# A change to a kernel

A Trainium2 kernel in Tile for eight cores. Each change is traced through the code before it is run; then its result is given, and at the end why.

## The inputs

From the reference program:

~~~python
kernel_name = 'mk_seq_preln_d1_jaxref_r4_333e51'
~~~

The reference program's inputs, by name, type and shape, before any split over the cores:

~~~text
L0_attn_u: bfloat16 [8, 1024, 256]
L0_attn_W_in: bfloat16 [2088, 256]
L0_attn_conv_w: bfloat16 [544, 1, 4]
L0_attn_conv_b: bfloat16 [544]
L0_attn_dt_bias: bfloat16 [8]
L0_attn_A_log: bfloat16 [8]
L0_attn_D_param: bfloat16 [8]
L0_attn_ln_gamma: bfloat16 [512]
L0_attn_ln_beta: bfloat16 [512]
L0_attn_W_gate: bfloat16 [512, 512]
L0_attn_b_gate: bfloat16 [512]
L0_attn_W_out: bfloat16 [256, 1024]
L0_ffn_W_fc: bfloat16 [1024, 256]
L0_ffn_ln_w: bfloat16 [1024]
L0_ffn_ln_b: bfloat16 [1024]
L0_ffn_W_proj: bfloat16 [256, 1024]
~~~

## The kernel

This version passes the check below.

~~~python
import contextlib
import concourse.bass as bass
from concourse import mybir
from concourse.kernels.custom_comms.operand import get_peer_info
from concourse.libnrt import ArmIdentity
BF = mybir.dt.bfloat16
F32 = mybir.dt.float32
ALU = mybir.AluOpType
AF = mybir.ActivationFunctionType
P = 128
T = 1024
NT = 8
D = 256
DI = 512
H = 8
N = 16
HID = 1024
PIECES = (2, 2, 1, 1, 1, 1)
def input_shard_spec():
    return {"L0_attn_u": (("core_a", "core_b", "hbm"), None, None)}
def kernel(tc, ins, outs):
    nc = tc.nc
    V, S, G, PE, SP = nc.vector, nc.scalar, nc.gpsimd, nc.tensor, nc.sync
    MM = PE.matmul
    u = ins["L0_attn_u"]
    W_in = ins["L0_attn_W_in"]
    conv_w = ins["L0_attn_conv_w"]
    conv_b = ins["L0_attn_conv_b"]
    out = outs[0]
    X = mybir.AxisListType.X
    with contextlib.ExitStack() as es:
        per = es.enter_context(tc.sbuf_pool(name="per", bufs=1))
        wk = es.enter_context(tc.sbuf_pool(name="wk", bufs=2))
        psm = es.enter_context(tc.psum_pool(name="psm", bufs=1))
        early = contextlib.ExitStack()
        pa = early.enter_context(tc.sbuf_pool(name="pa", bufs=1))
        wk3 = early.enter_context(tc.sbuf_pool(name="wk3", bufs=3))
        BANKS = {"g": 2, "x": 2, "y": 2, "s": 1, "t": 1}
        def bank(shape, dt, tag):
            return psm.tile(shape, dt, name=tag, bufs=BANKS[tag])
        def pt(name, shape, dt=BF):
            return per.tile(shape, dt, name=name)
        def pe_(name, shape, dt=BF):
            return pa.tile(shape, dt, name=name)
        def row(ap1d):
            return ap1d.unsqueeze(0).broadcast_to((P, ap1d.shape[0]))
        S.preload_act_table_set("natural_log_exp_and_others")
        U = pt("U", [P, NT, D])
        for q in range(4):
            SP.dma_start(out=U[:, q * 2:(q + 1) * 2, :], in_=u[0, q * 256:(q + 1) * 256, :].rearrange("(i p) d -> p i d", p=P))
        WbT = pe_("WbT", [P, 2, 48])
        SP.dma_start_transpose(out=WbT[:], in_=W_in[2040:2088, :])
        WxT = pe_("WxT", [P, 2, DI])
        SP.dma_start_transpose(out=WxT[:], in_=W_in[1536:2048, :])
        brow = pe_("brow", [P, 552])
        V.memset(brow[:].bitcast(F32), 0.0)
        S.dma_start(out=brow[0:1, 544:552], in_=ins["L0_attn_dt_bias"][:].unsqueeze(0))
        S.dma_start(out=brow[0:1, 0:544], in_=conv_b[:].unsqueeze(0))
        cwbc = pe_("cwbc", [P, 32, 4])
        S.dma_start(out=cwbc[:].rearrange("p c k -> p (c k)"), in_=row(conv_w[DI:DI + 32, 0, :].rearrange("c k -> (c k)")))
        alog = pt("alog", [P, H])
        S.dma_start(out=alog[:], in_=row(ins["L0_attn_A_log"][:]))
        cw = pe_("cw", [P, 4, 4])
        S.dma_start(out=cw[:], in_=conv_w[0:DI, 0, :].rearrange("(b p) k -> p b k", p=P))
        dpar = pt("dpar", [P, H])
        S.dma_start(out=dpar[:], in_=row(ins["L0_attn_D_param"][:]))
        WzT = pe_("WzT", [P, 2, 1024])
        SP.dma_start_transpose(out=WzT[:, :, DI:2 * DI], in_=W_in[DI:2 * DI, :])
        SP.dma_start_transpose(out=WzT[:, :, 0:DI], in_=W_in[0:DI, :])
        vr = pt("vr", [P, P])
        V.memset(vr[:].bitcast(F32), 0.0)
        r0 = 0
        for nm, n in (("L0_attn_ln_gamma", 4), ("L0_attn_ln_beta", 4), ("L0_attn_b_gate", 4), ("L0_ffn_ln_w", 8), ("L0_ffn_ln_b", 8)):
            SP.dma_start(out=vr[r0:r0 + n, :], in_=ins[nm][:].rearrange("(b p) -> b p", p=P))
            r0 += n
        WfT = pt("WfT", [P, 2, HID])
        SP.dma_start_transpose(out=WfT[:], in_=ins["L0_ffn_W_fc"][:, :])
        WpT = pt("WpT", [P, 8, D])
        SP.dma_start_transpose(out=WpT[:], in_=ins["L0_ffn_W_proj"][:, :])
        WgT = pt("WgT", [P, 4, DI])
        SP.dma_start_transpose(out=WgT[:], in_=ins["L0_attn_W_gate"][:, :])
        WoT = pt("WoT", [P, 8, D])
        SP.dma_start_transpose(out=WoT[:], in_=ins["L0_attn_W_out"][:, :])
        onesb = pt("onesb", [P, P])
        G.memset(onesb[:], 1.0)
        warm = bank([P, 4, P], F32, "g")
        for _ in range(20):
            MM(warm[:], onesb[:], onesb[:].unsqueeze(1).broadcast_to((P, 4, P)), start=True, stop=True)
        def keep_warm(n, tag):
            wt = bank([P, 4, P], F32, tag)
            for _ in range(n):
                MM(wt[:], onesb[:], onesb[:].unsqueeze(1).broadcast_to((P, 4, P)), start=True, stop=True)
        ident = pt("ident", [P, P])
        G.affine_select(ident[:], onesb[:], pattern=[[-1, P]], compare_op=ALU.is_equal, fill=0.0, base=0, channel_multiplier=1)
        epsb = pt("epsb", [P, 1], F32)
        G.memset(epsb[:], 1e-5)
        mhalf = pt("mhalf", [P, 4], F32)
        G.memset(mhalf[:], -0.5)
        zt = pt("zt", [P, 8])
        G.memset(zt[:].bitcast(F32), 0.0)
        onesf = pt("onesf", [P, P], F32)
        G.memset(onesf[:], 1.0)
        T80 = pe_("T80", [P, NT, 80])
        G.memset(T80[:].rearrange("p a b -> p (a b)").bitcast(F32), 0.0)
        tri = pe_("tri", [P, P], F32)
        G.affine_select(tri[:], onesf[:], pattern=[[1, P]], compare_op=ALU.is_ge, fill=0.0, base=0, channel_multiplier=-1)
        W4 = pe_("W4", [P, 2, 4, 32])
        hmask = pt("hmask", [P, H], F32)
        G.affine_select(hmask[:], onesf[:, 0:H], pattern=[[-N, H]], compare_op=ALU.is_ge, fill=0.0, base=0, channel_multiplier=1)
        G.affine_select(hmask[:], hmask[:], pattern=[[N, H]], compare_op=ALU.is_ge, fill=0.0, base=N - 1, channel_multiplier=-1)
        sel = []
        for nm, bases in (("selv", (0, 8)), ("selc", (64, 72))):
            parts = []
            for j, b0 in enumerate(bases):
                t = pt(f"{nm}{j}", [P, H], F32)
                G.affine_select(t[:], onesf[:, 0:H], pattern=[[-1, H]], compare_op=ALU.is_equal, fill=0.0, base=-b0, channel_multiplier=1)
                parts.append(t)
            G.tensor_tensor(parts[0][:], parts[0][:], parts[1][:], op=ALU.add)
            sel.append(parts[0])
        selv, selc = sel
        lsel = pt("lsel", [P, 2], F32)
        G.affine_select(lsel[:, 0:1], onesf[:, 0:1], pattern=[[0, 1]], compare_op=ALU.is_ge, fill=0.0, base=-64, channel_multiplier=1)
        G.affine_select(lsel[:, 1:2], onesf[:, 0:1], pattern=[[0, 1]], compare_op=ALU.is_ge, fill=0.0, base=15, channel_multiplier=-1)
        BC80 = pe_("BC80", [P, 2, NT, 80])
        G.memset(BC80[:].rearrange("p a b c -> p (a b c)").bitcast(F32), 0.0)
        bmask = pe_("bmask", [P, H, 64])
        G.tensor_copy(bmask[:], hmask[:].unsqueeze(2).broadcast_to((P, H, 64)))
        dI = pe_("dI", [P, H, P])
        G.tensor_tensor(dI[:], ident[:].unsqueeze(1).broadcast_to((P, H, P)), dpar[:].unsqueeze(2).broadcast_to((P, H, P)), op=ALU.mult)
        xnT = pe_("xnT", [P, 2, 3 + T])
        mv1 = pt("mv1", [P, NT, 2], F32)
        lv1 = pt("lv1", [P, NT], F32)
        rs1 = pt("rs1", [P, NT], F32)
        nm1 = pt("nm1", [P, 4], F32)
        xpT = pe_("xpT", [P, 4, 3 + T])
        mlpT = pt("mlpT", [P, 4, T])
        x0T = mlpT
        cwf = pe_("cwf", [P, 4, 4], F32)
        diag = pe_("diag", [P, 4, 4, P])
        c3 = lambda name, dt=F32: per.tile([P, NT, H], dt, name=name)
        def mkdiag(lo_, hi_):
            for j in range(lo_, hi_):
                (G if j >= 8 else V).tensor_scalar(diag[:, j // 4, j % 4, :], ident[:], cwf[:, j // 4, j % 4:j % 4 + 1], None, op0=ALU.mult)
        def proj(wcol, Wt, hf, tag):
            pp = bank([P, 512], F32, tag)
            for dk in range(2):
                MM(pp[:], Wt[:, dk, wcol:wcol + P], xnT[:, dk, 3 + hf * 512:3 + (hf + 1) * 512], start=(dk == 0), stop=(dk == 1))
            return pp
        def xevac(b, hf, pp):
            dst = xpT[:, b, 3 + hf * 512:3 + (hf + 1) * 512]
            if b >= 1:
                V.tensor_copy(dst, pp[:])
                return
            with tc.issue_after(lins.ins):
                S.copy(dst, pp[:])
        man = contextlib.ExitStack()
        man.enter_context(tc.manual_schedule(engines={mybir.EngineType.DVE, mybir.EngineType.Activation}))
        V.memset(xnT[:, :, 0:3], 0.0)
        V.memset(xpT[:, :, 0:3], 0.0)
        aneg = per.tile([P, H], F32, name="aneg")
        xns = []
        def stats(i):
            st = wk.tile([P, 6], F32, name="bnst", bufs=4)
            V.bn_stats(st[:], U[:, i, :])
            return st
        def lnexp(sl_):
            S.activation(lv1[:, sl_], mv1[:, sl_, 1], AF.Ln, bias=epsb[:])
            S.activation(rs1[:, sl_], lv1[:, sl_], AF.Exp, scale=-0.5)
        def norm_act(i):
            xn = wk.tile([P, D], BF, name="xn", bufs=6)
            S.activation(xn[:], U[:, i, :], AF.Identity, scale=rs1[:, i:i + 1], bias=nm1[:, i:i + 1])
            return xn
        def norm_dve(i):
            xn = wk.tile([P, D], BF, name="xn", bufs=6)
            V.tensor_scalar(xn[:], U[:, i, :], mv1[:, i, 0:1], rs1[:, i:i + 1], op0=ALU.subtract, op1=ALU.mult)
            return xn
        sts = []
        for i in range(NT):
            sts.append(stats(i))
            if i in (1, 2, 3):
                V.bn_aggr(mv1[:, i - 1, :], sts[i - 1][:])
            if i == 3:
                V.bn_aggr(mv1[:, 3, :], sts[3][:])
                lnexp(slice(0, 4))
            if i in (5, 6):
                V.bn_aggr(mv1[:, i - 1, :], sts[i - 1][:])
            if i == 5:
                V.scalar_tensor_tensor(nm1[:], mv1[:, 0:4, 0], -1.0, rs1[:, 0:4], op0=ALU.mult, op1=ALU.mult)
                xns = [norm_act(0), norm_act(1)]
        V.bn_aggr(mv1[:, 6, :], sts[6][:])
        V.bn_aggr(mv1[:, 7, :], sts[7][:])
        lnexp(slice(4, 8))
        xns += [norm_act(2), norm_dve(3)]
        def xpose(tp, ii, xn):
            for dk in range(2):
                PE.transpose(tp[:, dk, ii * P:(ii + 1) * P], xn[:, dk * P:(dk + 1) * P], ident[:])
        tps = [bank([P, 2, 512], BF, "x") for _ in range(2)]
        for ii in range(4):
            xpose(tps[0], ii, xns[ii])
        V.tensor_copy(cwf[:], cw[:])
        mkdiag(8, 16)
        for ii in range(4):
            xpose(tps[1], ii, norm_dve(4 + ii))
        keep_warm(3, "y")
        S.copy(xnT[:, :, 3:515], tps[0][:])
        for dk in range(2):
            V.tensor_tensor(W4[:, dk, :, :], WbT[:, dk, 8:40].unsqueeze(1).broadcast_to((P, 4, 32)),
                            cwbc[:].rearrange("p c k -> p k c"), op=ALU.mult)
        V.tensor_copy(xnT[:, :, 515:1027], tps[1][:])
        mkdiag(0, 4)
        dtp = bank([P, NT, H], F32, "s")
        for i in range(NT):
            MM(dtp[:, i, :], onesb[:], brow[:, 544:552], start=True, stop=False)
            for dk in range(2):
                MM(dtp[:, i, :], xnT[:, dk, i * P + 3:i * P + 3 + P], WbT[:, dk, 40:48], start=False, stop=(dk == 1))
        S.activation(aneg[:], alog[:], AF.Exp)
        dtx = dtp[:]
        ab = c3("ab")
        S.activation(ab[:], dtx, AF.Abs)
        mkdiag(4, 8)
        ee = c3("ee")
        S.activation(ee[:], ab[:], AF.Exp, scale=-1.0)
        sl = c3("sl")
        S.activation(sl[:], ee[:], AF.Ln, bias=1.0)
        dt = c3("dt")
        V.scalar_tensor_tensor(dt[:], dtx, 0.0, sl[:], op0=ALU.max, op1=ALU.add)
        a = c3("a")
        V.scalar_tensor_tensor(a[:], dt[:], -1.0, aneg[:].unsqueeze(1).broadcast_to((P, NT, H)), op0=ALU.mult, op1=ALU.mult)
        dtc = c3("dtc")
        V.tensor_scalar(dtc[:], dt[:], 1e-19, None, op0=ALU.max)
        lnd = c3("lnd")
        S.activation(lnd[:], dtc[:], AF.Ln)
        cump = bank([P, 2, NT * H], F32, "y")
        MM(cump[:, 0, :], tri[:], a[:].rearrange("p c h -> p (c h)"), start=True, stop=True)
        MM(cump[:, 1, :], onesf[:], a[:].rearrange("p c h -> p (c h)"), start=True, stop=True)
        cum = cump[:, 0, :].rearrange("p (c h) -> p c h", h=H)
        tot = cump[:, 1, :].rearrange("p (c h) -> p c h", h=H)
        wv = c3("wv")
        V.tensor_tensor(wv[:], lnd[:], cum, op=ALU.subtract)
        V.tensor_copy(T80[:, :, 0:8], cum)
        V.tensor_copy(T80[:, :, 64:72], wv[:])
        V.tensor_tensor(T80[:, :, 8:16], cum, T80[:, :, 0:8], op=ALU.subtract)
        V.tensor_tensor(T80[:, :, 72:80], wv[:], T80[:, :, 64:72], op=ALU.subtract)
        hlp = bank([80, T], BF, "t")
        for c in range(NT):
            PE.transpose(hlp[:, c * P:(c + 1) * P], T80[:, c, :], ident[:])
        keep_warm(7, "x")
        we = c3("we")
        V.tensor_tensor(we[:], wv[:], tot, op=ALU.add)
        tsel = c3("tsel")
        V.tensor_tensor(tsel[:], tot, hmask[:].unsqueeze(1).broadcast_to((P, NT, H)), op=ALU.mult)
        ecum = c3("ecum", BF)
        S.activation(ecum[:], cum, AF.Exp)
        dsum = pt("dsum", [P, NT], F32)
        V.tensor_reduce(dsum[:], tsel[:], op=ALU.add, axis=X)
        HL = pe_("HL", [80, T])
        L = pe_("L", [80, T])
        V.tensor_copy(HL[:, 0:512], hlp[:, 0:512])
        lins = S.activation(L[:, 0:512], HL[:, 0:512], AF.Identity, scale=lsel[0:80, 0:1], bias=lsel[0:80, 1:2])
        man.close()
        R = pe_("R", [80, H, T])
        E = pe_("E", [P, NT, H, P])
        def mkR(h, hf):
            ts = slice(hf * 512, (hf + 1) * 512)
            (G if hf and h < 5 else V).tensor_scalar(R[:, h, ts], HL[:, ts], selv[0:80, h:h + 1], selc[0:80, h:h + 1], op0=ALU.mult, op1=ALU.add)
        def epj(c, j):
            ep = bank([P, 512], F32, "yyx"[(c + j) % 3])
            MM(ep[:], L[:, c * P:(c + 1) * P], R[:, j * 4:(j + 1) * 4, c * P:(c + 1) * P], start=True, stop=True)
            S.activation(E[:, c, j * 4:(j + 1) * 4, :].rearrange("p h t -> p (h t)"), ep[:], AF.Exp)
            Ej = E[:, c, j * 4:(j + 1) * 4]
            G.affine_select(Ej, Ej, pattern=[[0, 4], [1, P]], compare_op=ALU.is_ge, fill=0.0, base=0, channel_multiplier=-1)
        def x0proj(b):
            for hf in range(2):
                pp = proj(DI + b * P, WzT, hf, "g")
                (S.copy if b else V.tensor_copy)(x0T[:, b, hf * 512:(hf + 1) * 512], pp[:])
        for h in range(4):
            mkR(h, 0)
        V.tensor_copy(HL[:, 512:], hlp[:, 512:])
        G.tensor_scalar(L[:, 512:], HL[:, 512:], lsel[0:80, 0:1], lsel[0:80, 1:2], op0=ALU.mult, op1=ALU.add)
        bcp = bank([P, NT, 32], F32, "s")
        for i in range(NT):
            MM(bcp[:, i, :], onesb[:], brow[:, 512:544], start=True, stop=False)
            for k in range(4):
                for dk in range(2):
                    MM(bcp[:, i, :], xnT[:, dk, i * P + k:i * P + k + P], W4[:, dk, k, :], start=False, stop=(k == 3 and dk == 1))
        xproj = lambda b, hf: xevac(b, hf, proj(b * P, WxT, hf, "g"))
        for hf in range(2):
            xproj(0, hf)
        for c in range(4):
            epj(c, 0)
        for h in range(4, 8):
            mkR(h, 0)
        bcs = pe_("bcs", [P, NT, 32], F32)
        sg = pe_("sg", [P, NT, 32], F32)
        bins = V.tensor_copy(bcs[:], bcp[:])
        S.activation(sg[:], bcs[:], AF.Exp, scale=-1.0)
        S.activation(sg[:], sg[:], AF.Ln, bias=1.0)
        S.activation(sg[:], sg[:], AF.Exp, scale=-1.0)
        wend = c3("wend", BF)
        S.activation(wend[:], we[:], AF.Exp)
        BC = pe_("BC", [P, NT, 32])
        V.tensor_tensor(BC[:], bcs[:], sg[:], op=ALU.mult)
        for j in range(2):
            V.tensor_copy(BC80[:, j, :, 0:N], BC[:, :, j * N:(j + 1) * N])
        dec = pt("dec", [P, NT], F32)
        S.activation(dec[:], dsum[:], AF.Exp)
        for hf in range(2):
            xproj(1, hf)
        for c in range(4):
            epj(c, 1)
        for h in range(4):
            mkR(h, 1)
        for hf in range(2):
            xproj(2, hf)
        for c in range(4, 8):
            epj(c, 0)
        for h in range(4, 8):
            mkR(h, 1)
        for hf in range(2):
            xproj(3, hf)
        Bw = pe_("Bw", [P, NT, H, N])
        Cw = pe_("Cw", [P, NT, H, N])
        for dst, o, wgt in ((Cw, N, ecum), (Bw, 0, wend)):
            G.tensor_tensor(dst[:], BC[:, :, o:o + N].unsqueeze(2).broadcast_to((P, NT, H, N)), wgt[:].unsqueeze(3).broadcast_to((P, NT, H, N)), op=ALU.mult)
        bT = pe_("bT", [80, 2, T])
        CwT = pe_("CwT", [P, T])
        CB = pe_("CB", [P, NT, P])
        def mulM(c):
            (G if c >= 6 else V).tensor_tensor(E[:, c], E[:, c], CB[:, c, :].unsqueeze(1).broadcast_to((P, H, P)), op=ALU.mult)
        for j in range(2):
            tp = bank([80, T], BF, "t")
            for c in range(NT):
                PE.transpose(tp[:, c * P:(c + 1) * P], BC80[:, j, c, :], ident[:])
            V.tensor_copy(bT[:, j, :], tp[:])
        for c in range(4, 8):
            epj(c, 1)
        x0proj(0)
        for g in range(2):
            cbp = bank([P, 4, P], F32, "s")
            for cc in range(4):
                c = g * 4 + cc
                MM(cbp[:, cc, :], bT[:, 0, c * P:(c + 1) * P], bT[:, 1, c * P:(c + 1) * P], start=True, stop=True)
            V.tensor_copy(CB[:, g * 4:(g + 1) * 4, :], cbp[:])
        mulM(0)
        mulM(1)
        x0proj(1)
        mulM(2)
        tp = bank([P, T], BF, "t")
        for c in range(NT):
            PE.transpose(tp[:, c * P:(c + 1) * P], Cw[:, c].rearrange("p h n -> p (h n)"), ident[:])
        V.tensor_copy(CwT[:], tp[:])
        mulM(3)
        x0proj(2)
        mulM(4)
        x0proj(3)
        vp = bank([P, P], BF, "s")
        PE.transpose(vp[:], vr[:], ident[:])
        vecf = pt("vecf", [P, 28], F32)
        vins = V.tensor_copy(vecf[:], vp[:, 0:28])
        hbg = pt("hbg", [P, 4], F32)
        V.tensor_scalar(hbg[:], vecf[:, 8:12], 0.5, None, op0=ALU.mult)
        thr = pt("thr", [P, 4], F32)
        Wq = pt("Wq", [P, 8, D])
        lo = pe_("lo", [P, 1024])
        bsum = pt("bsum", [P, D], F32)
        wsm = pt("wsm", [P, D], F32)
        asum = pt("asum", [P, 4], F32)
        def absum(w, j):
            with tc.issue_after(sins[-1].ins):
                flat = (WfT, WpT)[w][:].rearrange("p a b -> p (a b)")
                S.activation(lo[:], flat[:, j * 1024:(j + 1) * 1024], AF.Abs, accum_out=asum[:, 2 * w + j:2 * w + j + 1])
        def quant_thr():
            gp = bank([P, 2], F32, "t")
            av = asum[:].rearrange("p (w j) -> p w j", j=2)
            for j in range(2):
                MM(gp[:], onesf[:], av[:, :, j], start=(j == 0), stop=(j == 1))
            V.tensor_scalar(thr[:, 0:2], gp[:], 1.0 / (HID * D), 1e-6, op0=ALU.mult, op1=ALU.add)
            V.tensor_scalar(thr[:, 0:2], thr[:, 0:2], 0.5, None, op0=ALU.mult)
            V.tensor_scalar(thr[:, 2:4], thr[:, 0:2], -1.0, None, op0=ALU.mult)
        def quant_w(w, js=(0, 1)):
            flat = (WfT, WpT)[w][:].rearrange("p a b -> p (a b)")
            for j in js:
                part = flat[:, j * 1024:(j + 1) * 1024]
                V.tensor_scalar(lo[:], part, thr[:, 2 + w:3 + w], None, op0=ALU.is_lt)
                V.tensor_scalar(part, part, thr[:, w:w + 1], None, op0=ALU.is_gt)
                V.tensor_tensor(part, part, lo[:], op=ALU.subtract)
        def quant_sums():
            for hb in range(8):
                V.tensor_scalar(Wq[:, hb, :], WpT[:, hb, :], vecf[:, 12 + hb:13 + hb], None, op0=ALU.mult)
        gb = T80[:, :, 0:34]
        hl34 = HL[0:34, 0:D]
        sel2 = pe_("sel2", [34, 2])
        rsel = HL[0:34, D:2 * D].rearrange("p (a b) -> p a b", a=2)
        def quant_consts():
            G.memset(T80[:].rearrange("p a b -> p (a b)").bitcast(F32), 0.0)
            for o in (0, 32):
                V.tensor_copy(gb[:, :, o:o + 2], vecf[:, 12:28].rearrange("p (a b) -> p b a", a=2))
            G.tensor_tensor(sel2[:, 0:2], ident[0:34, 0:2], ident[0:34, 32:34], op=ALU.add)
            G.tensor_copy(rsel, sel2[:].unsqueeze(2).broadcast_to((34, 2, P)))
        def quant_sums2():
            rp_ = bank([34, D], F32, "g")
            for hb in range(8):
                MM(rp_[:], gb[:, hb, :], WpT[:, hb, :], start=(hb == 0), stop=(hb == 7))
            V.tensor_copy(hl34, rp_[:])
            V.tensor_tensor(hl34[32:34, :], rp_[32:34, :], hl34[32:34, :], op=ALU.subtract)
        def quant_sums3():
            sp2 = bank([P, 2, D], F32, "g")
            for j in range(2):
                MM(sp2[:, j, :], rsel[:, j, :], hl34, start=True, stop=True)
            S.copy(wsm[:], sp2[:, 0, :])
            S.copy(bsum[:], sp2[:, 1, :])
        xs = pe_("xs", [P, NT, DI])
        ynT = pt("ynT", [P, 4, T])
        mvy = pt("mvy", [P, NT, 2], F32)
        rsy = pt("rsy", [P, NT, 3], F32)
        nmy = pt("nmy", [P, NT], F32)
        Ssts = [pe_(f"Sst{j}", [P, DI], F32) for j in range(2)]
        Sbds = [None] * NT
        sins = []
        def conv(i):
            xp = bank([P, DI], F32, "x")
            MM(xp[:], onesb[:], brow[:, 0:512], start=True, stop=False)
            for b in range(4):
                for k in range(4):
                    MM(xp[:, b * P:(b + 1) * P], xpT[:, b, i * P + k:i * P + k + P], diag[:, b, k, :], start=False, stop=(b == 3 and k == 3))
            sins.append(S.activation(xs[:, i, :], xp[:], AF.Silu))
        def state(c):
            sp = bank([P, DI], F32, "s")
            MM(sp[:], Bw[:, c].rearrange("p h n -> p (h n)"), xs[:, c, :], start=True, stop=True)
            Sst = Ssts[c % 2]
            if c == 0:
                V.tensor_copy(Sst[:], sp[:])
            else:
                V.scalar_tensor_tensor(Sst[:], Ssts[1 - c % 2][:], dec[:, c:c + 1], sp[:], op0=ALU.mult, op1=ALU.add)
            Sbds[c] = wk3.tile([P, H, 64], BF, name="Sbd", bufs=6)
            G.tensor_tensor(Sbds[c][:], Sst[:].rearrange("p (h q) -> p h q", h=H), bmask[:], op=ALU.mult)
        def zproj(b, hf):
            pz = bank([P, 512], F32, "g")
            for dk in range(2):
                MM(pz[:], WzT[:, dk, b * P:(b + 1) * P], xnT[:, dk, 3 + hf * 512:3 + (hf + 1) * 512], start=(dk == 0), stop=(dk == 1))
            zs = wk3.tile([P, 512], BF, name="zs")
            sins.append(S.activation(zs[:], pz[:], AF.Silu))
            V.tensor_tensor(mlpT[:, b, hf * 512:(hf + 1) * 512], x0T[:, b, hf * 512:(hf + 1) * 512], zs[:], op=ALU.mult)
        def yout(c):
            yp = bank([P, DI], F32, "yyyyyyxy"[c])
            if c > 0:
                MM(yp[:], CwT[:, c * P:(c + 1) * P], Sbds[c - 1][:].rearrange("p h q -> p (h q)"), start=True, stop=False)
            for h in range(H):
                sl_ = slice(h * 64, (h + 1) * 64)
                MM(yp[:, sl_], E[:, c, h, :], xs[:, c, sl_], start=(c == 0), stop=False)
                MM(yp[:, sl_], dI[:, h, :], xs[:, c, sl_], start=False, stop=(c == 0 or h == H - 1))
            st = wk.tile([P, 6], F32, name="bnst", bufs=4)
            V.bn_stats(st[:], yp[:])
            V.bn_aggr(mvy[:, c, :], st[:])
            V.tensor_scalar(rsy[:, c, 0:1], mvy[:, c, 1:2], 1e-5, None, op0=ALU.add)
            G.tensor_tensor(rsy[:, c, 1:2], rsy[:, c, 0:1], mhalf[:, 0:1], op=ALU.pow)
            V.tensor_scalar(nmy[:, c:c + 1], mvy[:, c, 0:1], -1.0, None, op0=ALU.mult)
            bias = G.tensor_tensor(rsy[:, c, 2:3], nmy[:, c:c + 1], rsy[:, c, 1:2], op=ALU.mult)
            if c == NT - 1:
                with tc.issue_after(bias.ins):
                    G.memset(every[0][:, 0, 0, 0:1], 0.0)
            yn = wk.tile([P, DI], BF, name="yn")
            S.activation(yn[:], yp[:], AF.Identity, scale=rsy[:, c, 1:2], bias=rsy[:, c, 2:3])
            if c in (0, 1, 2, 4, 5):
                SP.dma_start_transpose(out=ynT[:, :, c * P:(c + 1) * P], in_=yn[:])
                return
            tp = bank([P, 4, P], BF, "t")
            for b in range(4):
                PE.transpose(tp[:, b, :], yn[:, b * P:(b + 1) * P], ident[:])
            S.copy(ynT[:, :, c * P:(c + 1) * P], tp[:])
        y2 = [pt(f"y2{hf}", [P, 4, 512]) for hf in range(2)]
        def affine(hf):
            ts = slice(hf * 512, (hf + 1) * 512)
            for b in range(4):
                V.tensor_scalar(ynT[:, b, ts], ynT[:, b, ts], vecf[:, b:b + 1], vecf[:, 4 + b:5 + b], op0=ALU.mult, op1=ALU.add)
        def gate(hf, ob):
            ts = slice(hf * 512, (hf + 1) * 512)
            gp = bank([P, 512], F32, "g")
            for kb in range(4):
                MM(gp[:], WgT[:, kb, ob * P:(ob + 1) * P], ynT[:, kb, ts], start=(kb == 0), stop=(kb == 3))
            th = wk.tile([P, 512], BF, name="th")
            S.activation(th[:], gp[:], AF.Tanh, bias=hbg[:, ob:ob + 1], scale=0.5)
            V.scalar_tensor_tensor(y2[hf][:, ob, :], th[:], 1.0, ynT[:, ob, ts], op0=ALU.add, op1=ALU.mult)
        conv(0)
        absum(0, 0)
        mulM(5)
        state(0)
        zproj(0, 0)
        conv(1)
        absum(0, 1)
        mulM(6)
        state(1)
        zproj(0, 1)
        mulM(7)
        X1 = pt("X1", [P, NT, D], F32)
        every = [pt(f"every{q}", [P, 7, n, D]) for q, n in enumerate(PIECES)]
        xn2T = pt("xn2T", [P, 2, T])
        mv2 = pt("mv2", [P, NT, 2], F32)
        rs2 = pt("rs2", [P, NT, 4], F32)
        def out_pre(g):
            op = bank([P, 2, D], F32, "sxyy"[g])
            MM(op[:], ident[:], U[:, 2 * g:2 * g + 2, :], start=True, stop=False)
            for j in range(2):
                i = 2 * g + j
                for kb in range(4):
                    MM(op[:, j, :], mlpT[:, kb, i * P:(i + 1) * P], WoT[:, kb, :], start=False, stop=False)
            return op
        def out_suf(g, op):
            gs = slice(2 * g, 2 * g + 2)
            for j in range(2):
                ii = (2 * g + j) % 4
                for kb in range(4):
                    MM(op[:, j, :], y2[g // 2][:, kb, ii * P:(ii + 1) * P], WoT[:, 4 + kb, :], start=False, stop=(j == 1 and kb == 3))
            sts = []
            for j in range(2):
                st = wk.tile([P, 6], F32, name="bnst", bufs=4)
                V.bn_stats(st[:], op[:, j, :])
                sts.append(st)
            for j in range(2):
                V.bn_aggr(mv2[:, 2 * g + j, :], sts[j][:])
            pw = V.tensor_scalar(rs2[:, gs, 0], mv2[:, gs, 1], 1e-5, None, op0=ALU.add)
            G.tensor_tensor(rs2[:, gs, 1], rs2[:, gs, 0], mhalf[:, 0:2], op=ALU.pow)
            if True:
                k = 2 * g + 1
                with tc.issue_after(pw.ins):
                    pw = V.tensor_scalar(rs2[:, k, 2:3], mv2[:, k, 0:1], -1.0, None, op0=ALU.mult)
                G.tensor_tensor(rs2[:, k, 3:4], rs2[:, k, 1:2], rs2[:, k, 2:3], op=ALU.mult)
            return pw
        def out_norm(g, op):
            xns = []
            for j in range(2):
                i = 2 * g + j
                xn = wk.tile([P, D], BF, name="xn", bufs=6)
                if j == 1:
                    S.activation(xn[:], op[:, j, :], AF.Identity, scale=rs2[:, i, 1:2], bias=rs2[:, i, 3:4])
                else:
                    V.tensor_scalar(xn[:], op[:, j, :], mv2[:, i, 0:1], rs2[:, i, 1:2], op0=ALU.subtract, op1=ALU.mult)
                xns.append(xn)
            return xns
        def out_res(g, op):
            V.tensor_tensor(X1[:, 2 * g:2 * g + 2, :], op[:], bsum[:].unsqueeze(1).broadcast_to((P, 2, D)), op=ALU.add)
        def outp2(g):
            op = out_pre(g)
            pw = out_suf(g, op)
            with tc.issue_after(pw.ins):
                out_res(g, op)
            return out_norm(g, op)
        def tpose(tp, g, xns):
            for ii, xn in enumerate(xns):
                for dk in range(2):
                    PE.transpose(tp[:, dk, ii * P:(ii + 1) * P], xn[:, dk * P:(dk + 1) * P], ident[:])
            n = len(xns) * P
            S.copy(xn2T[:, :, g * 256:g * 256 + n], tp[:, :, 0:n])
        zn = [(b, hf) for b in range(1, 4) for hf in range(2)]
        for c in range(6):
            d = c + 2
            conv(d)
            if d < NT - 1:
                state(d)
            zproj(*zn[c])
            yout(c)
            if c in (1, 2):
                absum(1, c - 1)
            if c == 2:
                quant_thr()
            if c == 3:
                quant_w(1)
            elif c == 4:
                quant_consts()
                quant_sums()
            elif c == 5:
                quant_w(0, (0,))
        with tc.issue_after(sins[-1].ins):
            S.preload_act_table_set("gelu_and_others")
        yout(6)
        yout(7)
        affine(0)
        for ob in range(4):
            gate(0, ob)
        with tc.issue_after(vins.ins):
            V.tensor_scalar(WoT[:, 4:8, :].rearrange("p a b -> p (a b)"), WoT[:, 4:8, :].rearrange("p a b -> p (a b)"), 0.5, None, op0=ALU.mult)
        affine(1)
        quant_sums2()
        quant_sums3()
        xa = outp2(0)
        xa += outp2(1)
        quant_w(0, (1,))
        for ob in range(4):
            gate(1, ob)
        tpose(bank([P, 2, 512], BF, "t"), 0, xa[0:2])
        tpose(bank([P, 2, 512], BF, "s"), 1, xa[2:4])
        early.close()
        pl = es.enter_context(tc.sbuf_pool(name="pl", bufs=1, reuse_waits="tile"))
        hTs = [pl.tile([P, 8, 512], BF, name=f"hT{hf}") for hf in range(2)]
        hT2s = [pl.tile([P, 8, 512], BF, name=f"hTq{hf}") for hf in range(2)]
        mine = [pl.tile([P, n, D], BF, name=f"mine{q}") for q, n in enumerate(PIECES)]
        fl = lambda t: t[:].rearrange("p r i d -> p r (i d)")
        m2s = [pt(f"m2{g}", [P, 5, 4], F32) for g in range(3)]
        GROUPS = ((0, 4), (4, 6), (6, 8))
        SB = "sts"
        last = []
        def fc(g, hooks={}):
            t0, t1 = GROUPS[g]
            n = (t1 - t0) * P
            hf, o = t0 // 4, (t0 % 4) * P
            per_bank = 512 // n
            hT, hT2 = hTs[hf], hT2s[hf]
            sp = bank([P, t1 - t0, 2], F32, SB[g])
            MM(sp[:].rearrange("p a b -> p (a b)"), onesb[:], zt[:, 0:2 * (t1 - t0)], start=True, stop=False)
            steps = [list(range(h, h + per_bank)) for h in range(0, 8, per_bank)]
            def stat(k):
                for hb in steps[k]:
                    for ii in range(t1 - t0):
                        for j, src in enumerate((hT, hT2)):
                            MM(sp[:, ii, j:j + 1], src[:, hb, o + ii * P:o + (ii + 1) * P], onesb[:, 0:1], start=False, stop=(hb == 7 and ii == t1 - t0 - 1 and j == 1))
            for k, hbs in enumerate(steps):
                fp = bank([P, per_bank, n], F32, "xxt"[k % 3] if g == 0 else "x")
                for jj, hb in enumerate(hbs):
                    for dk in range(2):
                        MM(fp[:, jj, :], WfT[:, dk, hb * P:(hb + 1) * P], xn2T[:, dk, t0 * P:t1 * P], start=(dk == 0), stop=(dk == 1))
                hs = slice(hbs[0], hbs[-1] + 1)
                S.activation(hT[:, hs, o:o + n], fp[:], AF.Gelu)
                (G if k == 0 and g == 0 else V).tensor_tensor(hT2[:, hs, o:o + n], hT[:, hs, o:o + n], hT[:, hs, o:o + n], op=ALU.mult)
                if k >= 2:
                    stat(k - 2)
                if k in hooks:
                    hooks[k]()
            def flush():
                stat(len(steps) - 2)
                stat(len(steps) - 1)
                return chain if g else chain()
            def chain():
                m2 = m2s[g]
                N_ = slice(0, t1 - t0)
                if True:
                    V.tensor_scalar(m2[:, 0, N_], sp[:, :, 0], -1.0 / HID, None, op0=ALU.mult)
                V.tensor_tensor(m2[:, 1, N_], m2[:, 0, N_], m2[:, 0, N_], op=ALU.mult)
                V.scalar_tensor_tensor(m2[:, 2, N_], sp[:, :, 1], 1.0 / HID, m2[:, 1, N_], op0=ALU.mult, op1=ALU.subtract)
                last[:] = [V.tensor_scalar(m2[:, 2, N_], m2[:, 2, N_], 0.0, 1e-5, op0=ALU.max, op1=ALU.add)]
                if g == 0:
                    for N2 in (slice(0, 2), slice(2, 4)):
                        G.tensor_tensor(m2[:, 3, N2], m2[:, 2, N2], mhalf[:, N2], op=ALU.pow)
                else:
                    G.tensor_tensor(m2[:, 3, N_], m2[:, 2, N_], mhalf[:, N_], op=ALU.pow)
                    G.tensor_tensor(m2[:, 4, N_], m2[:, 0, N_], m2[:, 3, N_], op=ALU.mult)
            return flush
        FT = "ggyyggyy"
        def fmain(i):
            hf, ii = divmod(i, 4)
            pp = bank([P, D], F32, FT[i])
            for hb in range(8):
                MM(pp[:], hTs[hf][:, hb, ii * P:(ii + 1) * P], Wq[:, hb, :], start=(hb == 0), stop=(hb == 7))
            return pp
        def m2of(i):
            g = 0 if i < 4 else i // 2 - 1
            return m2s[g], i - GROUPS[g][0]
        def centre(i, pp):
            m2, k = m2of(i)
            pm = pl.tile([P, D], F32, name=f"pm{i}")
            V.scalar_tensor_tensor(pm[:], wsm[:], m2[:, 0, k:k + 1], pp[:], op0=ALU.mult, op1=ALU.add)
            return pm
        def zfix(i):
            m2, k = m2of(i)
            V.scalar_tensor_tensor(X1[:, i, :], wsm[:], m2[:, 4, k:k + 1], X1[:, i, :], op0=ALU.mult, op1=ALU.add)
        def fin(i, pp):
            m2, k = m2of(i)
            q = next(q for q in range(len(PIECES)) if sum(PIECES[:q + 1]) > i)
            V.scalar_tensor_tensor(mine[q][:, i - sum(PIECES[:q]), :], pp[:], m2[:, 3, k:k + 1], X1[:, i, :], op0=ALU.mult, op1=ALU.add)
        def fproj(q):
            for i in range(sum(PIECES[:q]), sum(PIECES[:q + 1])):
                fin(i, centre(i, fmain(i)))
        by_logical = {a.logical: a for a in (ArmIdentity(k, n=128) for k in range(128))}
        def peer_of(arm):
            return get_peer_info(arm.pa, by_logical[arm.logical - arm.logical % 8].pa)
        with tc.collective(replica_groups=[list(range(8))], shared_outs=[fl(e) for e in every], sems=len(PIECES)) as cc:
            def send(q):
                for arm in tc.SwitchCoreId([mybir.EngineType.Pool], n=128):
                    r = arm.logical % 8
                    n = bin(peer_of(arm).peer_dma_mask).count("1") if r else 0
                    if r:
                        to = peer_of(arm)
                        cc.remote_dma(fl(every[q])[:, r - 1, :], mine[q][:].rearrange("p i d -> p (i d)"), remote_sem=cc.sems[q],
                                      pid=to.peer_pid, routing_id=to.peer_routing_id, dma_engine_mask=to.peer_dma_mask)
                    else:
                        if q == 0:
                            cc.wait_entry_barrier(synchronizes=[fl(every[0])])
                        got = sum(bin(peer_of(by_logical[arm.logical + k]).peer_dma_mask).count("1") for k in range(1, 8))
                        cc.wait_inc(cc.sems[q], got, acquire=[fl(every[q])])
            xb, xc = [], []
            f0 = fc(0, {3: lambda: xb.extend(outp2(2)), 5: lambda: xc.extend(outp2(3))})
            f0()
            tp = bank([P, 2, 512], BF, "t")
            tpose(tp, 2, xb)
            fproj(0)
            send(0)
            tpose(tp, 3, xc)
            fproj(1)
            send(1)
            f1 = fc(1)
            with tc.manual_schedule(engines={mybir.EngineType.DVE}):
                pm = {}
                def early4():
                    f1()()
                    pm[4] = centre(4, fmain(4))
                def send4():
                    fin(4, pm[4])
                    send(2)
                f2 = fc(2, {1: early4, 2: send4})
                chain2 = f2()
                zfix(5)
                fin(5, fmain(5))
                send(3)
                chain2()
                fin(6, centre(6, fmain(6)))
                send(4)
                zfix(7)
                fin(7, fmain(7))
                send(5)
            pid = SP.partition_id()
            with tc.If(pid == 0):
                for q, n in enumerate(PIECES):
                    for j in range(n):
                        i = sum(PIECES[:q]) + j
                        SP.dma_start(out=out[0, i * P:(i + 1) * P, :], in_=mine[q][:, j, :])
                        SP.dma_start(out=out[1:8, i * P:(i + 1) * P, :].rearrange("r p d -> p r d"), in_=every[q][:, :, j, :])
~~~

## The check

Each version is built for the chip and then run in the instruction-level simulator with its race detector on. The run must end, and the outputs must be finite and agree with the reference within bounds. A version can fail by a data race, a semaphore race, a deadlock, NaN or inf, wrong values, a read of memory that it has not written, or a refusal by the build. The simulator fills memory that was never written with NaN and refuses most reads of bytes that still belong to an earlier tile. Tile gives a tile its slot at its first write; tiles of one tag take their slots in the order in which the code first writes them, while other ready work may be reordered; a deadlock over slots is found when the kernel is built. The race detector takes semaphore waits and drains, with what follows from them, as order. Queue order serves between TensorE's matmuls and transposes, except in the row-tile case below; on another engine it does not order a compute instruction's write after an earlier compute instruction's read, whatever the distance. It also counts as data races, when nothing orders them, two engines on one PSUM bank and 32-partition quadrant, reads included; two matmuls from different row tiles of one tiling mode into one bank and quadrant; and two Pool instructions in which different Q7 cores both read or both write the same 16 partitions, the cores being counted from each operand's start partition. A wait on an engine's compute instruction covers its earlier compute instructions. Most reads of SBUF or PSUM bytes last written under another tensor's name are refused, padding included.

## Change 1, to the kernel above

~~~diff
--- before.py
+++ after.py
@@ -121,7 +121,7 @@
         lsel = pt("lsel", [P, 2], F32)
         G.affine_select(lsel[:, 0:1], onesf[:, 0:1], pattern=[[0, 1]], compare_op=ALU.is_ge, fill=0.0, base=-64, channel_multiplier=1)
         G.affine_select(lsel[:, 1:2], onesf[:, 0:1], pattern=[[0, 1]], compare_op=ALU.is_ge, fill=0.0, base=15, channel_multiplier=-1)
-        BC80 = pe_("BC80", [P, 2, NT, 80])
+        BC80 = pe_("BC80", [P, 2, NT, 32])
         G.memset(BC80[:].rearrange("p a b c -> p (a b c)").bitcast(F32), 0.0)
         bmask = pe_("bmask", [P, H, 64])
         G.tensor_copy(bmask[:], hmask[:].unsqueeze(2).broadcast_to((P, H, 64)))
@@ -322,16 +322,13 @@
         Cw = pe_("Cw", [P, NT, H, N])
         for dst, o, wgt in ((Cw, N, ecum), (Bw, 0, wend)):
             G.tensor_tensor(dst[:], BC[:, :, o:o + N].unsqueeze(2).broadcast_to((P, NT, H, N)), wgt[:].unsqueeze(3).broadcast_to((P, NT, H, N)), op=ALU.mult)
-        bT = pe_("bT", [80, 2, T])
+        bT = pe_("bT", [P, 2, 2, P])
         CwT = pe_("CwT", [P, T])
         CB = pe_("CB", [P, NT, P])
         def mulM(c):
             (G if c >= 6 else V).tensor_tensor(E[:, c], E[:, c], CB[:, c, :].unsqueeze(1).broadcast_to((P, H, P)), op=ALU.mult)
         for j in range(2):
-            tp = bank([80, T], BF, "t")
-            for c in range(NT):
-                PE.transpose(tp[:, c * P:(c + 1) * P], BC80[:, j, c, :], ident[:])
-            V.tensor_copy(bT[:, j, :], tp[:])
+            SP.dma_start_transpose(out=bT[:, j], in_=BC80[:, j].rearrange("p c n -> p (c n)"))
         for c in range(4, 8):
             epj(c, 1)
         x0proj(0)
@@ -339,16 +336,14 @@
             cbp = bank([P, 4, P], F32, "s")
             for cc in range(4):
                 c = g * 4 + cc
-                MM(cbp[:, cc, :], bT[:, 0, c * P:(c + 1) * P], bT[:, 1, c * P:(c + 1) * P], start=True, stop=True)
+                rows = slice(cc * 32, cc * 32 + N)
+                MM(cbp[:, cc, :], bT[rows, 0, g, :], bT[rows, 1, g, :], start=True, stop=True)
             V.tensor_copy(CB[:, g * 4:(g + 1) * 4, :], cbp[:])
         mulM(0)
         mulM(1)
         x0proj(1)
         mulM(2)
-        tp = bank([P, T], BF, "t")
-        for c in range(NT):
-            PE.transpose(tp[:, c * P:(c + 1) * P], Cw[:, c].rearrange("p h n -> p (h n)"), ident[:])
-        V.tensor_copy(CwT[:], tp[:])
+        SP.dma_start_transpose(out=CwT[:].rearrange("p (c t) -> p c t", c=NT), in_=Cw[:].rearrange("p c h n -> p (c h n)"))
         mulM(3)
         x0proj(2)
         mulM(4)
@@ -461,7 +456,7 @@
                     G.memset(every[0][:, 0, 0, 0:1], 0.0)
             yn = wk.tile([P, DI], BF, name="yn")
             S.activation(yn[:], yp[:], AF.Identity, scale=rsy[:, c, 1:2], bias=rsy[:, c, 2:3])
-            if c in (0, 1, 2, 4, 5):
+            if c < 6:
                 SP.dma_start_transpose(out=ynT[:, :, c * P:(c + 1) * P], in_=yn[:])
                 return
             tp = bank([P, 4, P], BF, "t")
~~~

### Trace

1. The hunks, in order.
 - BC80 shrinks from `[P, 2, NT, 80]` to `[P, 2, NT, 32]` (pool `pa`); its memset is unchanged in text.
 - bT goes from `[80, 2, T]` to `[P, 2, 2, P]`. The two PE transposes into tag "t" and their VectorE copies become two `SP.dma_start_transpose` calls.
 - The CB matmuls take `rows = slice(cc * 32, cc * 32 + N)` of bT, output still `cbp` (tag "s", one slot).
 - CwT is filled by one DMA transpose instead of eight PE transposes, tag "t" and a copy.
 - In yout, `c < 6` sends chunk 3 through the DMA transpose too.

2. BC80 size and initial bytes. Per partition it holds 2·8·32 = 512 bf16, or 1024 bytes, against 2560 before. The memset views it as 256 fp32 words, an even split, starting on a tile boundary, so the whole tile is written under its own name. Later `V.tensor_copy(BC80[:, j, :, 0:N], BC[:, :, j * N:(j + 1) * N])` fills columns 0 to 15 of each 32, and 16 to 31 stay zero. bT falls from 4096 to 1024 bytes per partition. Space shrinks, so no sum is needed.

3. Does the bT transpose put the data where the matmul looks? The input `BC80[:, j].rearrange("p c n -> p (c n)")` is [128, 256] and contiguous, since c has step 32 and n runs 32. The output `bT[:, j]` is [128, 2, 128]. The form is the one of `ynT[:, :, c*P:(c+1)*P]` from a [128, 512] yn: input column 128·k + r lands on partition r, block k. Input column c·32 + n gives block c // 4 and partition (c % 4)·32 + n. For c = 0 that is block 0, partitions 0 to 15. For c = 5 it is block 1, partitions 32 to 47. For c = 7 it is block 1, partitions 96 to 111. The reads `bT[rows, 0, g, :]` with c = g·4 + cc match all three. All 128 partitions are written. Values agree.

4. Legality and ordering of the DMA transposes. Dtype is bf16, 2 bytes; the partition dimension is 128, a multiple of 16; the destination is SBUF; the issuer is SP, which is HWDGE. These meet the Trainium skill's page on DMA, which also warns that transposes on two different streams corrupt each other. Every transpose in this file is issued from SP, so there is one stream. For the bT transposes the source writers are V copies and a G memset, and the readers are PE; Tile tracks all of these as ordinary tile accesses and emits the semaphores.

5. CwT. The input `Cw[:].rearrange("p c h n -> p (c h n)")` is [128, 1024], since h·n = 128. Column c·128 + hn goes to partition hn, block c. The output view `p (c t)` with c = 8 puts block c at columns c·128 to c·128 + 127. yout reads `CwT[:, c * P:(c + 1) * P]` as before, which matches. The destination is written whole by one DMA.

6. Tag "t" after the removals. Earlier there was `hlp`, then two bT uses, then the Cw use, then `gp` in quant_thr. Now `hlp` is followed directly by `gp`. hlp's last read is `V.tensor_copy(HL[:, 512:], hlp[:, 512:])`, long before quant_thr, and the slot release carries that wait. No cycle arises.

7. yout(3). With `c < 6` the DMA writes `ynT[:, :, 384:512]` from yn and returns; chunks 6 and 7 keep the PE path. affine(0) reads columns 0 to 511 on VectorE, after the DMA by Tile's tracking. The yn slot (two buffers) is released when the DMA has read it. This closes.

8. The CB matmuls by hand. Is anything different besides the rows? Before, each operand was `bT[:, j, c * P:(c + 1) * P]`, 80 partitions from partition 0, so each of the four used the same full-height row position. Now K = 16:
 - cc = 0: rows 0 to 15, start partition 0, row tile 0, output `cbp[:, 0, :]`, bytes 0 to 511.
 - cc = 1: rows 32 to 47, row tile at 32, output bytes 512 to 1023.
 - cc = 2: rows 64 to 79, row tile at 64, output bytes 1024 to 1535.
 - cc = 3: rows 96 to 111, row tile at 96, output bytes 1536 to 2047.
 Start partitions 0, 32, 64 and 96 are the legal ones, and both operands share them. M is 128, so each output covers all four quadrants, in the one bank of tag "s" (4·128 fp32 = 2 KiB).

9. Are these four writes ordered? The Trainium skill on PSUM says that different row tiles cannot access the same bank at the same time, that the hardware does not enforce it, and that two writes from different row tiles of one tiling mode raise a collision. Its TensorE page says that matmuls whose row groups differ run concurrently, a few nanoseconds apart. A wait between cc = 0 and cc = 1 would close it for those two. The printed loop has only `MM(cbp[:, cc, :], ...)` four times in a row, all on TensorE. Between two TensorE instructions Tile supplies queue order only, which does not suffice across row tiles, and no other engine's result lies between them. The one V copy comes after all four. Disjoint columns do not help, because the conflict is per bank and quadrant.

10. Could the zero flags add a second fault? Each matmul has `start=True, stop=True` and nothing accumulates in cbp, so clearing the bank's bits loses nothing; the stored data stay. For g = 1 the slot waits on `V.tensor_copy(CB[:, g * 4:(g + 1) * 4, :], cbp[:])`, so the groups are ordered against each other.

11. Weighing. Layouts, values, slots and DMA legality all hold, and the new operands look acceptable to the build. The remaining fault is on every schedule: four matmuls of the 32-row mode, at four row positions, write one bank and all its quadrants with nothing but queue order between them. The check counts that pair as a data race. The forecast is a data race at the cbp matmuls with g = 0, cc = 0 and cc = 1.

Verdict before the run: it fails with a data race (chance of passing: 5 in 100).

### Result

The version failed with a data race.

~~~text
concourse.bass_interp.WorkerRaceCondition: Worker process crashed during simulation: 1 (exit code 1), 2 (exit code 1), 3 (exit code 1), 4 (exit code 1), 5 (exit code 1), 6 (exit code 1), 7 (exit code 1), 8 (exit code 1)
Worker 1 raised bass_rust.PsumBankConflict: PSUM bank conflict (core 0): PE WRITE(s_610) and the earlier PE WRITE(s_610) both use PSUM bank 6, partitions 0-31, and nothing orders them: the earlier instruction is PE instruction #376 and engine PE is only synchronized with PE instructions through #358. PSUM collision: two Tensor Engine matmuls from different row tiles (stationary operands at SBUF partitions 0 and 32, tiling mode 32x128) write the same PSUM bank quadrant (partitions 0-127 and 0-127) without ordering. The PE array runs different row tiles of one tiling mode concurrently; on trn2 t [cut]
Prior Instruction I-611 :  PE Matmult wait:S[DMAHW0_88]>=64 out=[dt.float32@s_610_set:[[512, 128], [1, 128]]] in=[dt.bfloat16@bT_581_set+256:[[512, 16], [1, 128]], dt.bfloat16@bT_581_set:[[512, 16], [1, 128]]] start_tensor_calc=True stop_tensor_calc=True tile_size=(32, 128) tile_position=(0, 0) ldweights=False  layer=timed_kernel
Current Instruction I-612 :  PE Matmult out=[dt.float32@s_610_set+128:[[512, 128], [1, 128]]] in=[dt.bfloat16@bT_581_set+16640:[[512, 16], [1, 128]], dt.bfloat16@bT_581_set+16384:[[512, 16], [1, 128]]] start_tensor_calc=True stop_tensor_calc=True tile_size=(32, 128) tile_position=(32, 0) ldweights=False  layer=timed_kernel
Prior Instruction Traceback:
File "kernel.py", line 340, in kernel
MM(cbp[:, cc, :], bT[rows, 0, g, :], bT[rows, 1, g, :], start=True, stop=True)
Current Instruction Traceback:
File "kernel.py", l
~~~

## Trying a fix

Step 9 found this fault. PE #376 (I-611) is cc = 0 at tile_position (0, 0). I-612 is cc = 1 at (32, 0), in bank 6, with PE synchronized only through #358. A repair needs another engine's wait between row tiles; the message is cut after "on trn2 t".

~~~diff
--- before.py
+++ after.py
@@ -333,11 +333,11 @@
             epj(c, 1)
         x0proj(0)
-        for g in range(2):
-            cbp = bank([P, 4, P], F32, "s")
-            for cc in range(4):
-                c = g * 4 + cc
-                rows = slice(cc * 32, cc * 32 + N)
-                MM(cbp[:, cc, :], bT[rows, 0, g, :], bT[rows, 1, g, :], start=True, stop=True)
-            V.tensor_copy(CB[:, g * 4:(g + 1) * 4, :], cbp[:])
+        CBr = CB[:].rearrange("p (g r) t -> p r g t", g=2)
+        for cc in range(4):
+            cbp = bank([P, 2, P], F32, "s")
+            rows = slice(cc * 32, cc * 32 + N)
+            for g in range(2):
+                MM(cbp[:, g, :], bT[rows, 0, g, :], bT[rows, 1, g, :], start=True, stop=True)
+            V.tensor_copy(CBr[:, cc], cbp[:])
         mulM(0)
         mulM(1)
~~~

Each cbp now holds one row tile's two products. The next takes the single slot of tag "s" only after the VectorE copy, which itself waited for both matmuls, so row tiles are ordered. Chunk g * 4 + cc lands in its place in CB. PSUM stays at eight banks. The risks are the strided copy view and a later fault, perhaps in the CwT transpose or chunk 3, which the early stop hid; both look sound. Chance of passing: 85 in 100.

The patched version passed the check.

The run confirms that the patched version passes; it was not run on a chip. The patch cures the fault: every `cbp` now holds one row tile. Each row tile after the first waits for the previous VectorE copy, and there are four copies where there were two. "A repair needs another engine's wait between row tiles" is too strong: a separate PSUM bank per row tile would also do.

## Why change 1 failed

The deciding rule, stated by the check, the message and the Trainium skill's PSUM page, is that queue order does not serve between TensorE writes from different row tiles of one tiling mode into one bank and quadrant. Before the change every CB matmul read 80 partitions from partition 0, so all shared one row position.

A chip would be harmed: the PSUM page reports error 1004 for such writes at four or more fp32 columns per matmul, and these write 128.

The trace in hindsight. The forecast was right, and steps 8 and 9 decided it. One count in step 1 is off: the bT hunk removes sixteen PE transposes, eight for each j, into two tiles of tag "t", not two. That changes nothing in the argument. The failing run stops at the second CB matmul, so it does not itself settle what comes later; the patched version passes with the CwT transpose and `c < 6` left as they were, which bears out steps 5 and 7 for the check.

To carry over. When a change moves matmul operands to different start partitions with K of 64 or less, list the row tile and the PSUM bank of each output: matmuls from two row tiles of one tiling mode may not write one bank and quadrant unless a wait or an explicit drain, beyond queue order, lies between them.
